# A change to a kernel

A Trainium2 kernel in Tile for eight cores. Each change is traced through the code before it is run; then its result is given, and at the end why.

## The inputs

From the reference program:

~~~python
kernel_name = 'mk_adaln_d1_jaxref_r8_efa4a6'
~~~

The reference program's inputs, by name, type and shape, before any split over the cores:

~~~text
L0_attn_x: bfloat16 [2, 1024, 256]
L0_attn_g_norm: bfloat16 [256]
L0_attn_Wq: bfloat16 [256, 2048]
L0_attn_Wkv: bfloat16 [256, 256]
L0_attn_Wout: bfloat16 [2048, 256]
L0_attn_g_out: bfloat16 [256]
L0_ffn_router_w: bfloat16 [8, 256]
L0_ffn_w1: bfloat16 [8, 352, 256]
L0_ffn_w2: bfloat16 [8, 256, 176]
L0_c: bfloat16 [2, 256]
L0_wmod: bfloat16 [256, 1536]
~~~

## The kernel

This version passes the check below.

~~~python
import concourse.tile as tile
import concourse.bass as bass
from concourse import mybir
from concourse.masks import make_identity
BF = mybir.dt.bfloat16
F16 = mybir.dt.float16
F32 = mybir.dt.float32
U32 = mybir.dt.uint32
AF = mybir.ActivationFunctionType
OP = mybir.AluOpType
AX = mybir.AxisListType
ET = mybir.EngineType
_ALL = ("core_a", "core_b", "hbm")
GROUPS = [list(range(8))]
def input_shard_spec():
    return {
        "L0_attn_x": (None, _ALL, None),
        "L0_ffn_w1": (_ALL, None, None),
        "L0_ffn_w2": (_ALL, None, None),
    }
def kernel(tc, ins, outs):
    nc = tc.nc
    from contextlib import ExitStack
    with ExitStack() as ctx:
        sb = ctx.enter_context(tc.sbuf_pool(name="sb", bufs=1))
        wk = ctx.enter_context(tc.sbuf_pool(name="wk", bufs=2))
        dram = ctx.enter_context(tc.tile_pool(name="dram", bufs=1, space=bass.MemoryType.DRAM))
        psS = ctx.enter_context(tc.psum_pool(name="psS", bufs=3))
        psO = ctx.enter_context(tc.psum_pool(name="psO", bufs=3))
        psM = ctx.enter_context(tc.psum_pool(name="psM", bufs=2))
        every = [sb.tile([128, 8, 258], F16, name=f"every{b}") for b in range(2)]
        W1 = sb.tile([128, 4, 1408], BF, name="W1")
        W2d = dram.tile([8, 2, 88, 256], BF, name="W2d")
        fall = [sb.tile([128, 8, 256], BF, name=f"fall{b}") for b in range(2)]
        ctx.enter_context(tc.manual_schedule(engines={ET.PE, ET.Activation, ET.DVE, ET.Pool, ET.SP}))
        cc = ctx.enter_context(tc.collective(
            replica_groups=GROUPS, sems=6,
            shared_outs=[every[0][:], every[1][:], W1[:], W2d[:], fall[0][:], fall[1][:]]))
        _body(tc, nc, ins, outs[0], sb, wk, psS, psO, psM, every, W1, W2d, fall, cc)
def _body(tc, nc, ins, out, sb, wk, psS, psO, psM, every, W1, W2d, fall, cc):
    x_d, wmod_d, c_d = ins["L0_attn_x"], ins["L0_wmod"], ins["L0_c"]
    V, S, G, PE = nc.vector, nc.scalar, nc.gpsimd, nc.tensor
    def pm(shape, dt=F32, name="pm"):
        return psM.tile(shape, dt, tag="pm", name=name)
    def pS(shape, dt=F32, name="s"):
        return psS.tile(shape, dt, tag="s", name=name)
    def pO(shape, dt=F32, name="o"):
        return psO.tile(shape, dt, tag="o", name=name)
    cT = sb.tile([128, 2, 2], BF, name="cT")
    for b in range(2):
        nc.sync.dma_start(out=cT[:, b, :], in_=c_d[b].rearrange("(k p) -> p k", p=128))
    x = sb.tile([128, 2, 256], BF, name="x")
    nc.scalar.dma_start(out=x[:], in_=x_d.rearrange("b p c -> p b c"))
    wm0 = sb.tile([128, 2, 512], BF, name="wm0")
    wmr = wmod_d.rearrange("(k p) n -> p k n", p=128)
    nc.sync.dma_start(out=wm0[:], in_=wmr[:, :, 0:512])
    gn = sb.tile([128, 2], BF, name="gn")
    nc.sync.dma_start(out=gn[:], in_=ins["L0_attn_g_norm"].rearrange("(k p) -> p k", p=128))
    wkv = sb.tile([128, 2, 256], BF, name="wkv")
    nc.sync.dma_start(out=wkv[:], in_=ins["L0_attn_Wkv"].rearrange("(k p) n -> p k n", p=128))
    wq = sb.tile([128, 2, 2048], BF, name="wq")
    wqr = ins["L0_attn_Wq"].rearrange("(k p) n -> p k n", p=128)
    for i in range(2):
        nc.sync.dma_start(out=wq[:, :, 1024 * i:1024 * i + 1024], in_=wqr[:, :, 1024 * i:1024 * i + 1024])
    w1o = sb.tile([88, 4, 256], BF, name="w1o")
    nc.sync.dma_start(out=w1o[:], in_=ins["L0_ffn_w1"][0].rearrange("(t p) c -> p t c", p=88))
    w2o = sb.tile([128, 2, 176], BF, name="w2o")
    nc.sync.dma_start(out=w2o[:], in_=ins["L0_ffn_w2"][0].rearrange("(t p) c -> p t c", p=128))
    rw8 = sb.tile([8, 256], BF, name="rw8")
    nc.sync.dma_start(out=rw8[:], in_=ins["L0_ffn_router_w"][:, :])
    gob = sb.tile([128, 256], BF, name="gob")
    nc.sync.dma_start(out=gob[:], in_=ins["L0_attn_g_out"][:].partition_broadcast(128))
    mhalf = sb.tile([128, 4], F32, name="mhalf")
    V.memset(mhalf[:], -0.5)
    dz = sb.tile([128, 512], BF, name="dz")
    V.memset(dz[:], 0.0)
    send = [sb.tile([128, 258], F16, name=f"send{b}") for b in range(2)]
    for b in range(2):
        V.memset(send[b][:, 256:258], 1.0)
    warm = sb.tile([128, 1], F32, name="warm")
    S.activation(out=warm[:], in_=dz[:, 0:1], func=AF.Tanh)
    idb = sb.tile([128, 128], BF, name="idb")
    make_identity(nc, idb[:])
    idh = sb.tile([128, 128], F16, name="idh")
    V.tensor_copy(idh[:], idb[:])
    iota8 = sb.tile([128, 8], F32, name="iota8")
    G.iota(iota8[:], [[1, 8]], base=0, channel_multiplier=0, allow_small_or_imprecise_dtypes=True)
    dps = pS([128, 512], name="dummy")
    def dummies(n, w=512):
        for _ in range(n):
            PE.matmul(dps[:, 0:w], dz[:, 0:128], dz[:, 0:w], start=True, stop=True)
    dummies(8)
    th = sb.tile([128, 2, 2], F32, name="th")
    S.activation(out=th[:], in_=cT[:], func=AF.Tanh, scale=0.5)
    chc = sb.tile([128, 2, 2], F32, name="chc")
    V.tensor_scalar(chc[:], cT[:], 0.5, None, OP.mult)
    sc = sb.tile([128, 2, 2], F16, name="sc")
    V.scalar_tensor_tensor(sc[:], th[:], 1.0, chc[:], OP.add, OP.mult)
    def stats(src, name):
        st = sb.tile([128, 6], F32, name="st_" + name)
        V.bn_stats(st[:], src)
        mv = sb.tile([128, 2], F32, name="mv_" + name)
        V.bn_aggr(mv[:], st[:])
        return mv
    def rsq(out_ap, src, eps, eng=V):
        n = src.shape[-1]
        e = wk.tile([128, n], F32, name="rsq_e", bufs=6)
        eng.tensor_scalar(e[:], src, eps, None, OP.add)
        G.tensor_tensor(out_ap, e[:], mhalf[:, 0:n], OP.pow)
    r1 = [sb.tile([128, 1], F32, name=f"r1_{b}") for b in range(2)]
    xc = [sb.tile([128, 256], F32, name=f"xc{b}") for b in range(2)]
    for b in range(2):
        mv = stats(x[:, b, :], f"h1_{b}")
        rsq(r1[b][:], mv[:, 1:2], 1e-5)
        V.tensor_scalar(xc[b][:], x[:, b, :], mv[:, 0:1], None, OP.subtract)
    gnf = sb.tile([128, 2], F32, name="gnf")
    V.tensor_copy(gnf[:], gn[:])
    def mod_mm(dst, b, w, col):
        for k in range(2):
            PE.matmul(dst, sc[:, b, k:k + 1].to_broadcast([128, 128]), w[:, k, col:col + dst.shape[-1]],
                      start=(k == 0), stop=(k == 1))
    CA = [None, None]
    SA = [None, None]
    for b in range(2):
        CA[b] = pO([128, 256], name=f"ca{b}")
        mod_mm(CA[b][:], b, wm0, 256)
        SA[b] = pO([128, 256], name=f"sa{b}") if b == 0 else pS([128, 256], name="sa1")
        mod_mm(SA[b][:], b, wm0, 0)
    dummies(5, 256)
    xnT = [sb.tile([128, 2, 128], F16, name=f"xnT{b}") for b in range(2)]
    epsk = [sb.tile([128, 1], F32, name=f"epsk{b}") for b in range(2)]
    epsq = [sb.tile([128, 1], F32, name=f"epsq{b}") for b in range(2)]
    r2 = [sb.tile([128, 1], F32, name=f"r2_{b}") for b in range(2)]
    def head_xn(b):
        z = sb.tile([128, 256], F32, name=f"z{b}")
        V.scalar_tensor_tensor(z[:], CA[b][:], 1.0, xc[b][:], OP.add, OP.mult)
        h = sb.tile([128, 256], F32, name=f"h{b}")
        hs = sb.tile([128, 1], F32, name=f"hs{b}")
        V.scalar_tensor_tensor(h[:], z[:], r1[b][:], SA[b][:], OP.mult, OP.add, accum_out=hs[:])
        V.tensor_scalar(hs[:], hs[:], 1.0 / 256, None, OP.mult)
        xn = sb.tile([128, 256], F16, name=f"xn{b}")
        V.tensor_scalar(xn[:], h[:], hs[:], None, OP.subtract)
        tp = pm([128, 2, 128], F16, name="xnT_ps")
        for k in range(2):
            PE.transpose(tp[:, k, :], xn[:, k * 128:(k + 1) * 128], idh[:])
        V.tensor_scalar(xnT[b][:, 0, :], tp[:, 0, :], gnf[:, 0:1], None, OP.mult)
        S.activation(out=xnT[b][:, 1, :], in_=tp[:, 1, :], func=AF.Copy, scale=gnf[:, 1:2])
        mv = stats(h[:], f"h2_{b}")
        rsq(r2[b][:], mv[:, 1:2], 1e-5)
        V.tensor_scalar(epsk[b][:], mv[:, 1:2], 1e-5, 6.25e-14, OP.add, OP.mult)
        V.tensor_scalar(epsq[b][:], mv[:, 1:2], 1e-5, 2.0 ** -12 * 1e-12, OP.add, OP.mult)
    def head_kv1(b):
        kv = pm([128, 256], name="kv_ps")
        for k in range(2):
            PE.matmul(kv[:], xnT[b][:, k, :], wkv[:, k, :], start=(k == 0), stop=(k == 1))
        sqk = sb.tile([128, 128], F32, name=f"sqk{b}")
        ssk = sb.tile([128, 1], F32, name=f"ssk{b}")
        S.activation(out=sqk[:], in_=kv[:, 0:128], func=AF.Square, scale=0.25, accum_out=ssk[:])
        rk = sb.tile([128, 1], F32, name=f"rk{b}")
        rsq(rk[:], ssk[:], epsk[b][:], G)
        V.tensor_scalar(send[b][:, 128:256], kv[:, 128:256], r2[b][:], None, OP.mult)
        return kv, rk
    def head_kv2(b, kv, rk):
        kn = sb.tile([128, 128], F16, name=f"kn{b}")
        V.tensor_scalar(kn[:], kv[:, 0:128], rk[:], None, OP.mult)
        kt = pm([128, 128], F16, name="kT_ps")
        PE.transpose(kt[:], kn[:], idh[:])
        V.tensor_copy(send[b][:, 0:128], kt[:])
    def head_send(b):
        cc.remote_dma_broadcast_einops(every[b][:], send[b][:], remote_sem=cc.sems[b], repeat="R p f -> S p R f")
        cc.wait_inc(cc.sems[b], 16, acquire=[every[b][:]])
    qT = [sb.tile([128, 16, 128], F16, name=f"qT{b}") for b in range(2)]
    def q_chunk(b, j, alloc):
        qp = alloc([128, 4, 128], name="q_ps")
        for k in range(2):
            PE.matmul(qp[:], xnT[b][:, k, :], wq[:, k, j * 512:(j + 1) * 512], start=(k == 0), stop=(k == 1))
        yield
        ss = wk.tile([128, 4], F32, name="ss", bufs=4)
        sq = wk.tile([128, 4, 128], F32, name="sq")
        for h in range(4):
            S.activation(out=sq[:, h, :], in_=qp[:, h, :], func=AF.Square, scale=0.25, accum_out=ss[:, h:h + 1])
            if h % 2 == 1:
                yield
        r = wk.tile([128, 4], F32, name="rq", bufs=4)
        rsq(r[:], ss[:], epsq[b][:], G)
        yield
        yield
        qn = wk.tile([128, 4, 128], F16, name="qn", bufs=3)
        V.tensor_tensor(qn[:], qp[:], r[:].unsqueeze(2).to_broadcast([128, 4, 128]), OP.mult)
        yield
        yield
        tp = pm([128, 4, 128], F16, name="qT_ps")
        for h in range(4):
            PE.transpose(tp[:, h, :], qn[:, h, :], idh[:])
        yield
        V.tensor_copy(qT[b][:, 4 * j:4 * j + 4, :], tp[:])
        yield
    def run(g, n=99):
        for _ in range(n):
            if next(g, 0) == 0:
                return
    head_xn(0)
    kvA = head_kv1(0)
    q0 = q_chunk(0, 0, pO)
    run(q0, 4)
    q1 = q_chunk(0, 1, pO)
    run(q1, 1)
    head_kv2(0, *kvA)
    head_send(0)
    run(q0)
    run(q1)
    head_xn(1)
    q2 = q_chunk(0, 2, pO)
    run(q2, 4)
    kvB = head_kv1(1)
    q3 = q_chunk(0, 3, pO)
    run(q3, 4)
    head_kv2(1, *kvB)
    head_send(1)
    run(q2)
    run(q3)
    wm1 = sb.tile([128, 2, 1024], BF, name="wm1")
    nc.sync.dma_start(out=wm1[:], in_=wmr[:, :, 512:1536])
    wo = sb.tile([128, 16, 256], BF, name="wo")
    nc.sync.dma_start(out=wo[:], in_=ins["L0_attn_Wout"].rearrange("(k p) n -> p k n", p=128))
    w1t = sb.tile([128, 2, 352], BF, name="w1t")
    w2t = sb.tile([88, 2, 256], BF, name="w2t")
    W2 = sb.tile([128, 11, 256], BF, name="W2")
    esel = sb.tile([128, 1408], F16, name="esel")
    wpad = [sb.tile([128, 128], F16, name=f"wpad{b}") for b in range(2)]
    rwT = sb.tile([128, 2, 8], BF, name="rwT")
    def expert_prep():
        p1 = pm([128, 2, 352], BF, name="w1_ps")
        for k in range(2):
            for t in range(4):
                PE.transpose(p1[:, k, t * 88:(t + 1) * 88], w1o[:, t, k * 128:(k + 1) * 128], idb[0:88, 0:88])
        yield
        V.tensor_copy(w1t[:], p1[:])
        p2 = pm([88, 2, 256], BF, name="w2_ps")
        for t in range(2):
            for hh in range(2):
                PE.transpose(p2[:, t, hh * 128:(hh + 1) * 128], w2o[:, hh, t * 88:(t + 1) * 88], idb[:])
        yield
        V.tensor_copy(w2t[:], p2[:])
        rt = pm([128, 2, 8], BF, name="rw_ps")
        for k in range(2):
            PE.transpose(rt[:, k, :], rw8[:, k * 128:(k + 1) * 128], idb[0:8, 0:8])
        yield
        V.tensor_copy(rwT[:], rt[:])
        cc.remote_dma_broadcast_einops(
            W1[:].rearrange("p a (r i) -> p a r i", r=8), w1t[:].rearrange("p k (a i) -> p (k a) i", a=2),
            remote_sem=cc.sems[2], repeat="R p a i -> S p a R i")
        cc.remote_dma_broadcast_einops(
            W2d[:], w2t[:], remote_sem=cc.sems[3], repeat="R p t h -> S R t p h")
        cc.wait_inc(cc.sems[2], 16, acquire=[W1[:]])
        cc.wait_inc(cc.sems[3], 16, acquire=[W2d[:]])
        nc.sync.dma_start(out=W2[:], in_=W2d[:].rearrange("r t p h -> (r t p) h").rearrange("(m q) h -> q m h", q=128))
        yield
    def esel_prep():
        for b in range(2):
            G.memset(wpad[b][:], 0.0)
        G.memset(esel[:], 1.0)
        yield
        yield
        G.affine_select(out=esel[:], in_=esel[:], pattern=[[1, 1408]], compare_op=OP.is_ge, fill=0.0, base=0, channel_multiplier=-176)
        yield
        yield
        G.affine_select(out=esel[:], in_=esel[:], pattern=[[-1, 1408]], compare_op=OP.is_ge, fill=0.0, base=175, channel_multiplier=176)
        yield
    G1 = sb.tile([128, 2, 256], F32, name="G1")
    CB = sb.tile([128, 2, 256], F32, name="CB")
    SB = sb.tile([128, 2, 256], F32, name="SB")
    GB = sb.tile([128, 2, 256], F32, name="GB")
    gof = sb.tile([128, 256], F32, name="gof")
    def floor_sign(dst, src):
        s = wk.tile([128, 256], F32, name="fs_s")
        G.tensor_scalar(s[:], src, 0.0, 2.0, OP.is_ge, OP.mult)
        yield
        G.tensor_scalar(s[:], s[:], -1.0, None, OP.add)
        yield
        a = wk.tile([128, 256], F32, name="fs_a")
        G.tensor_tensor(a[:], src, s[:], OP.mult)
        yield
        G.tensor_scalar(a[:], a[:], 0.25, None, OP.max)
        yield
        G.tensor_tensor(dst, a[:], s[:], OP.mult)
        yield
    def mod_late(b):
        gt = wk.tile([128, 256], F32, name="gt")
        m = pm([128, 512], name="m1")
        mod_mm(m[:], b, wm1, 0)
        yield
        S.activation(out=gt[:], in_=m[:, 0:256], func=AF.Copy)
        yield
        S.activation(out=SB[:, b, :], in_=m[:, 256:512], func=AF.Copy)
        yield from floor_sign(G1[:, b, :], gt[:])
        G.tensor_tensor(G1[:, b, :], G1[:, b, :], gof[:], OP.mult)
        gt = wk.tile([128, 256], F32, name="gt")
        m = pm([128, 512], name="m2")
        mod_mm(m[:], b, wm1, 512)
        yield
        S.activation(out=CB[:, b, :], in_=m[:, 0:256], func=AF.Copy, bias=1.0)
        yield
        S.activation(out=gt[:], in_=m[:, 256:512], func=AF.Copy)
        yield from floor_sign(GB[:, b, :], gt[:])
    OT = [sb.tile([128, 16, 128], F16, name=f"OT{b}") for b in range(2)]
    Y = [None, None]
    def outproj(b, heads):
        for h in heads:
            PE.matmul(Y[b][:], OT[b][:, h, :], wo[:, h, :], start=(h == 0), stop=(h == 15))
    def group_post(b, g, o):
        on = wk.tile([128, 4, 128], F16, name="on")
        for i in range(2):
            rl = wk.tile([128, 2, 1], F32, name="rl")
            V.reciprocal(rl[:], o[i][:, :, 128:129])
            V.tensor_tensor(on[:, 2 * i:2 * i + 2, :], o[i][:, :, 0:128], rl[:].to_broadcast([128, 2, 128]), OP.mult)
        yield
        yield
        tp = pm([128, 4, 128], F16, name="oT_ps")
        for h in range(4):
            PE.transpose(tp[:, h, :], on[:, h, :], idh[:])
        yield
        V.tensor_copy(OT[b][:, 4 * g:4 * g + 4, :], tp[:])
        yield
        if b == 1:
            if g == 0:
                Y[1] = pm([128, 256], name="y_ps1")
            outproj(1, range(4 * g, 4 * g + 4))
            yield
    X1 = sb.tile([128, 2, 256], F32, name="X1")
    hT = [sb.tile([128, 2, 128], F16, name=f"hT{b}") for b in range(2)]
    wT = [sb.tile([128, 128], F16, name=f"wT{b}") for b in range(2)]
    def post_ln(b):
        y = Y[b]
        mv = stats(y[:], f"o1_{b}")
        r = sb.tile([128, 1], F32, name=f"ro1_{b}")
        rsq(r[:], mv[:, 1:2], 1e-5)
        t = wk.tile([128, 256], F32, name="t_o")
        V.scalar_tensor_tensor(t[:], y[:], mv[:, 0:1], G1[:, b, :], OP.subtract, OP.mult)
        yield
        yield
        V.scalar_tensor_tensor(X1[:, b, :], t[:], r[:], x[:, b, :], OP.mult, OP.add)
        mv2 = stats(X1[:, b, :], f"o2_{b}")
        rr = sb.tile([128, 1], F32, name=f"ro2_{b}")
        rsq(rr[:], mv2[:, 1:2], 1e-5)
        t2 = wk.tile([128, 256], F32, name="t_o2")
        V.scalar_tensor_tensor(t2[:], X1[:, b, :], mv2[:, 0:1], CB[:, b, :], OP.subtract, OP.mult)
        yield
        yield
        h = wk.tile([128, 256], F16, name="h_o")
        V.scalar_tensor_tensor(h[:], t2[:], rr[:], SB[:, b, :], OP.mult, OP.add)
        yield
        tp = pm([128, 2, 128], F16, name="hT_ps")
        for k in range(2):
            PE.transpose(tp[:, k, :], h[:, k * 128:(k + 1) * 128], idh[:])
        yield
        S.activation(out=hT[b][:], in_=tp[:], func=AF.Copy)
        yield
    def router(b):
        lp = pm([128, 8], name="lg_ps")
        for k in range(2):
            PE.matmul(lp[:], hT[b][:, k, :], rwT[:, k, :], start=(k == 0), stop=(k == 1))
        yield
        lg = wk.tile([128, 8], F32, name="lg")
        V.tensor_copy(lg[:], lp[:])
        m8 = wk.tile([128, 8], F32, name="m8")
        i8 = wk.tile([128, 8], U32, name="i8")
        V.max_with_indices(m8[:], i8[:], lg[:])
        d = wk.tile([128, 1], F32, name="dlt")
        V.tensor_tensor(d[:], m8[:, 0:1], m8[:, 1:2], OP.subtract)
        i8f = wk.tile([128, 2], F32, name="i8f")
        V.tensor_copy(i8f[:], i8[:, 0:2])
        yield
        tt = wk.tile([128, 1], F32, name="tt")
        S.activation(out=tt[:], in_=d[:], func=AF.Tanh, scale=0.5)
        yield
        pp = wk.tile([128, 2], F32, name="pp")
        V.tensor_scalar(pp[:, 0:1], tt[:], 0.25, 0.25, OP.mult, OP.add)
        V.tensor_scalar(pp[:, 1:2], tt[:], -0.25, 0.25, OP.mult, OP.add)
        wa = wk.tile([128, 8], F32, name="wa")
        V.tensor_scalar(wa[:], iota8[:], i8f[:, 0:1], pp[:, 0:1], OP.is_equal, OP.mult)
        wb = wk.tile([128, 8], F32, name="wb")
        V.tensor_scalar(wb[:], iota8[:], i8f[:, 1:2], pp[:, 1:2], OP.is_equal, OP.mult)
        V.tensor_tensor(wpad[b][:, 0:8], wa[:], wb[:], OP.add)
        yield
        wp = pm([128, 128], F16, name="wT_ps")
        PE.transpose(wp[:], wpad[b][:], idh[:])
        V.tensor_copy(wT[b][:], wp[:])
        yield
    act = [sb.tile([128, 11, 128], BF, name=f"act{b}") for b in range(2)]
    def moe_gu(b, m0, n):
        gp = pS([128, 4, 128], name="g_ps")
        for i in range(n):
            for k in range(2):
                PE.matmul(gp[:, i, :], W1[:, 2 * k, (m0 + i) * 128:(m0 + i + 1) * 128], hT[b][:, k, :],
                          start=(k == 0 and i == 0), stop=(k == 1 and i == n - 1), skip_group_check=True)
        t = wk.tile([128, 4, 128], F32, name="mt", bufs=3)
        S.activation(out=t[:, 0:n, :], in_=gp[:, 0:n, :], func=AF.Tanh, scale=0.5)
        up = pS([128, 4, 128], name="u_ps")
        for i in range(n):
            for k in range(2):
                PE.matmul(up[:, i, :], W1[:, 2 * k + 1, (m0 + i) * 128:(m0 + i + 1) * 128], hT[b][:, k, :],
                          start=(k == 0 and i == 0), stop=(k == 1 and i == n - 1), skip_group_check=True)
        return gp, up, t
    def moe_w(b, m0, n, gp, up, t):
        wp = pO([128, 4, 128], name="w_ps")
        for i in range(n):
            PE.matmul(wp[:, i, :], esel[:, (m0 + i) * 128:(m0 + i + 1) * 128], wT[b][:],
                      start=(i == 0), stop=(i == n - 1), skip_group_check=True)
        s1 = wk.tile([128, 4, 128], BF, name="s1", bufs=3)
        V.scalar_tensor_tensor(s1[:, 0:n, :], t[:, 0:n, :], 1.0, gp[:, 0:n, :], OP.add, OP.mult)
        wr = wk.tile([128, 4, 128], BF, name="wr", bufs=3)
        S.activation(out=wr[:, 0:n, :], in_=wp[:, 0:n, :], func=AF.Copy)
        u1 = wk.tile([128, 4, 128], BF, name="u1", bufs=3)
        V.tensor_tensor(u1[:, 0:n, :], up[:, 0:n, :], wr[:, 0:n, :], OP.mult)
        V.tensor_tensor(act[b][:, m0:m0 + n, :], s1[:, 0:n, :], u1[:, 0:n, :], OP.mult)
    CH = [(0, 4), (4, 4), (8, 3)]
    def down(b):
        y2 = pO([128, 256], name="y2_ps")
        for m in range(11):
            PE.matmul(y2[:], act[b][:, m, :], W2[:, m, :], start=(m == 0), stop=(m == 10))
        t = wk.tile([128, 256], F32, name="t_f")
        V.tensor_tensor(t[:], y2[:], GB[:, b, :], OP.mult)
        fin = sb.tile([128, 256], BF, name=f"fin{b}")
        V.tensor_tensor(fin[:], t[:], X1[:, b, :], OP.add)
        cc.remote_dma_broadcast_einops(fall[b][:], fin[:], remote_sem=cc.sems[4 + b], repeat="R p f -> S p R f")
        cc.wait_inc(cc.sems[4 + b], 16, acquire=[fall[b][:]])
        nc.sync.dma_start(out=out[b].rearrange("(r p) c -> p r c", p=128), in_=fall[b][:])
    steps = [(b, g, kb) for b in range(2) for g in range(4) for kb in range(8)]
    N = len(steps)
    P = [None] * N
    def qk(i):
        b, g, kb = steps[i]
        s = pS([128, 4, 128], name="s")
        PE.matmul(s[:], every[b][:, kb, 0:128], qT[b][:, 4 * g:4 * g + 4, :], start=True, stop=True)
        p = wk.tile([128, 4, 128], BF, name="p", bufs=4)
        S.activation(out=p[:], in_=s[:], func=AF.Exp)
        P[i] = p
    def chain(*gs):
        for g in gs:
            yield from g
    def post_a():
        Y[0] = pm([128, 256], name="y_ps0")
        for q in range(4):
            outproj(0, range(4 * q, 4 * q + 4))
            yield
        yield from post_ln(0)
        yield from router(0)
    V.tensor_copy(gof[:], gob[:])
    starts = {
        0: [chain(expert_prep(), q_chunk(1, 0, pm), q_chunk(1, 1, pm), q_chunk(1, 2, pm), q_chunk(1, 3, pm))],
        3: [esel_prep()],
        12: [chain(mod_late(0), mod_late(1))],
        36: [post_a()],
    }
    active = []
    qk(0)
    qk(1)
    o = None
    for i in range(N):
        b, g, kb = steps[i]
        if i + 2 < N:
            qk(i + 2)
        if kb == 0:
            o = [pO([128, 2, 129], name=f"o{j}") for j in range(2)]
        for h in range(4):
            PE.matmul(o[h // 2][:, h % 2, :], P[i][:, h, :], every[b][:, kb, 128:257],
                      start=(kb == 0 and h % 2 == 0), stop=(kb == 7 and h % 2 == 1), skip_group_check=True)
        if kb == 7:
            active.insert(0, group_post(b, g, o))
        active += starts.get(i, [])
        for f in list(active):
            if next(f, 0) == 0:
                active.remove(f)
    fl = chain(*active, post_ln(1))
    for m0, n in CH:
        a = moe_gu(0, m0, n)
        run(fl, 4)
        moe_w(0, m0, n, *a)
        run(fl, 2)
    down(0)
    run(fl)
    rt = router(1)
    for m0, n in CH:
        run(rt, 2)
        a = moe_gu(1, m0, n)
        if m0 == 0:
            run(rt)
        moe_w(1, m0, n, *a)
    down(1)
~~~

## The check

Each version is built for the chip and then run in the instruction-level simulator with its race detector on. The run must end, and the outputs must be finite and agree with the reference within bounds. A version can fail by a data race, a semaphore race, a deadlock, NaN or inf, wrong values, a read of memory that it has not written, or a refusal by the build. The simulator fills memory that was never written with NaN and refuses most reads of bytes that still belong to an earlier tile. Tile gives a tile its slot at its first write; tiles of one tag take their slots in the order in which the code first writes them, while other ready work may be reordered; a deadlock over slots is found when the kernel is built.

## Change 1, to the kernel above

~~~diff
--- before.py
+++ after.py
@@ -46,11 +46,10 @@
         return psS.tile(shape, dt, tag="s", name=name)
     def pO(shape, dt=F32, name="o"):
         return psO.tile(shape, dt, tag="o", name=name)
+    x = sb.tile([128, 2, 256], BF, name="x")
+    nc.sync.dma_start(out=x[:], in_=x_d.rearrange("b p c -> p b c"))
     cT = sb.tile([128, 2, 2], BF, name="cT")
-    for b in range(2):
-        nc.sync.dma_start(out=cT[:, b, :], in_=c_d[b].rearrange("(k p) -> p k", p=128))
-    x = sb.tile([128, 2, 256], BF, name="x")
-    nc.scalar.dma_start(out=x[:], in_=x_d.rearrange("b p c -> p b c"))
+    nc.scalar.dma_start(out=cT[:], in_=c_d.rearrange("b (k p) -> p b k", p=128))
     wm0 = sb.tile([128, 2, 512], BF, name="wm0")
     wmr = wmod_d.rearrange("(k p) n -> p k n", p=128)
     nc.sync.dma_start(out=wm0[:], in_=wmr[:, :, 0:512])
@@ -70,10 +69,10 @@
     nc.sync.dma_start(out=rw8[:], in_=ins["L0_ffn_router_w"][:, :])
     gob = sb.tile([128, 256], BF, name="gob")
     nc.sync.dma_start(out=gob[:], in_=ins["L0_attn_g_out"][:].partition_broadcast(128))
+    dz = sb.tile([128, 512], BF, name="dz")
+    V.memset(dz[:], 0.0)
     mhalf = sb.tile([128, 4], F32, name="mhalf")
     V.memset(mhalf[:], -0.5)
-    dz = sb.tile([128, 512], BF, name="dz")
-    V.memset(dz[:], 0.0)
     send = [sb.tile([128, 258], F16, name=f"send{b}") for b in range(2)]
     for b in range(2):
         V.memset(send[b][:, 256:258], 1.0)
@@ -89,32 +88,32 @@
     def dummies(n, w=512):
         for _ in range(n):
             PE.matmul(dps[:, 0:w], dz[:, 0:128], dz[:, 0:w], start=True, stop=True)
-    dummies(8)
+    dummies(6)
+    def stats(src, name):
+        st = sb.tile([128, 6], F32, name="st_" + name)
+        V.bn_stats(st[:], src)
+        mv = sb.tile([128, 2], F32, name="mv_" + name)
+        V.bn_aggr(mv[:], st[:])
+        return mv
+    def rsq(out_ap, src, eps):
+        n = src.shape[-1]
+        e = wk.tile([128, n], F32, name="rsq_e", bufs=6)
+        V.tensor_scalar(e[:], src, eps, None, OP.add)
+        G.tensor_tensor(out_ap, e[:], mhalf[:, 0:n], OP.pow)
+    r1 = [sb.tile([128, 1], F32, name=f"r1_{b}") for b in range(2)]
+    xc = [sb.tile([128, 256], F32, name=f"xc{b}") for b in range(2)]
+    def x_stats(b):
+        mv = stats(x[:, b, :], f"h1_{b}")
+        rsq(r1[b][:], mv[:, 1:2], 1e-5)
+        return mv
+    mv = x_stats(0)
     th = sb.tile([128, 2, 2], F32, name="th")
     S.activation(out=th[:], in_=cT[:], func=AF.Tanh, scale=0.5)
     chc = sb.tile([128, 2, 2], F32, name="chc")
     V.tensor_scalar(chc[:], cT[:], 0.5, None, OP.mult)
     sc = sb.tile([128, 2, 2], F16, name="sc")
     V.scalar_tensor_tensor(sc[:], th[:], 1.0, chc[:], OP.add, OP.mult)
-    def stats(src, name):
-        st = sb.tile([128, 6], F32, name="st_" + name)
-        V.bn_stats(st[:], src)
-        mv = sb.tile([128, 2], F32, name="mv_" + name)
-        V.bn_aggr(mv[:], st[:])
-        return mv
-    def rsq(out_ap, src, eps, eng=V):
-        n = src.shape[-1]
-        e = wk.tile([128, n], F32, name="rsq_e", bufs=6)
-        eng.tensor_scalar(e[:], src, eps, None, OP.add)
-        G.tensor_tensor(out_ap, e[:], mhalf[:, 0:n], OP.pow)
-    r1 = [sb.tile([128, 1], F32, name=f"r1_{b}") for b in range(2)]
-    xc = [sb.tile([128, 256], F32, name=f"xc{b}") for b in range(2)]
-    for b in range(2):
-        mv = stats(x[:, b, :], f"h1_{b}")
-        rsq(r1[b][:], mv[:, 1:2], 1e-5)
-        V.tensor_scalar(xc[b][:], x[:, b, :], mv[:, 0:1], None, OP.subtract)
-    gnf = sb.tile([128, 2], F32, name="gnf")
-    V.tensor_copy(gnf[:], gn[:])
+    V.tensor_scalar(xc[0][:], x[:, 0, :], mv[:, 0:1], None, OP.subtract)
     def mod_mm(dst, b, w, col):
         for k in range(2):
             PE.matmul(dst, sc[:, b, k:k + 1].to_broadcast([128, 128]), w[:, k, col:col + dst.shape[-1]],
@@ -126,63 +125,70 @@
         mod_mm(CA[b][:], b, wm0, 256)
         SA[b] = pO([128, 256], name=f"sa{b}") if b == 0 else pS([128, 256], name="sa1")
         mod_mm(SA[b][:], b, wm0, 0)
-    dummies(5, 256)
-    xnT = [sb.tile([128, 2, 128], F16, name=f"xnT{b}") for b in range(2)]
+    dummies(6, 256)
+    xnT = [[sb.tile([128, 128], F16, name=f"xnT{b}{k}") for k in range(2)] for b in range(2)]
     epsk = [sb.tile([128, 1], F32, name=f"epsk{b}") for b in range(2)]
     epsq = [sb.tile([128, 1], F32, name=f"epsq{b}") for b in range(2)]
     r2 = [sb.tile([128, 1], F32, name=f"r2_{b}") for b in range(2)]
-    def head_xn(b):
-        z = sb.tile([128, 256], F32, name=f"z{b}")
-        V.scalar_tensor_tensor(z[:], CA[b][:], 1.0, xc[b][:], OP.add, OP.mult)
-        h = sb.tile([128, 256], F32, name=f"h{b}")
-        hs = sb.tile([128, 1], F32, name=f"hs{b}")
-        V.scalar_tensor_tensor(h[:], z[:], r1[b][:], SA[b][:], OP.mult, OP.add, accum_out=hs[:])
-        V.tensor_scalar(hs[:], hs[:], 1.0 / 256, None, OP.mult)
-        xn = sb.tile([128, 256], F16, name=f"xn{b}")
-        V.tensor_scalar(xn[:], h[:], hs[:], None, OP.subtract)
+    z = [sb.tile([128, 256], F32, name=f"z{b}") for b in range(2)]
+    hh = [sb.tile([128, 256], F32, name=f"h{b}") for b in range(2)]
+    hs = [sb.tile([128, 1], F32, name=f"hs{b}") for b in range(2)]
+    xn = [sb.tile([128, 256], F16, name=f"xn{b}") for b in range(2)]
+    def z_op(b):
+        V.scalar_tensor_tensor(z[b][:], CA[b][:], 1.0, xc[b][:], OP.add, OP.mult)
+    def h_op(b):
+        V.scalar_tensor_tensor(hh[b][:], z[b][:], r1[b][:], SA[b][:], OP.mult, OP.add, accum_out=hs[b][:])
+    def hs_op(b):
+        V.tensor_scalar(hs[b][:], hs[b][:], 1.0 / 256, None, OP.mult)
+    def xn_op(b):
+        V.tensor_scalar(xn[b][:], hh[b][:], hs[b][:], None, OP.subtract)
+    gnf = sb.tile([128, 2], F32, name="gnf")
+    def xnT_op(b):
         tp = pm([128, 2, 128], F16, name="xnT_ps")
         for k in range(2):
-            PE.transpose(tp[:, k, :], xn[:, k * 128:(k + 1) * 128], idh[:])
-        V.tensor_scalar(xnT[b][:, 0, :], tp[:, 0, :], gnf[:, 0:1], None, OP.mult)
-        S.activation(out=xnT[b][:, 1, :], in_=tp[:, 1, :], func=AF.Copy, scale=gnf[:, 1:2])
-        mv = stats(h[:], f"h2_{b}")
+            PE.transpose(tp[:, k, :], xn[b][:, k * 128:(k + 1) * 128], idh[:])
+        V.tensor_scalar(xnT[b][0][:], tp[:, 0, :], gnf[:, 0:1], None, OP.mult)
+        S.activation(out=xnT[b][1][:], in_=tp[:, 1, :], func=AF.Copy, scale=gnf[:, 1:2])
+    def h_stats(b):
+        mv = stats(hh[b][:], f"h2_{b}")
         rsq(r2[b][:], mv[:, 1:2], 1e-5)
         V.tensor_scalar(epsk[b][:], mv[:, 1:2], 1e-5, 6.25e-14, OP.add, OP.mult)
         V.tensor_scalar(epsq[b][:], mv[:, 1:2], 1e-5, 2.0 ** -12 * 1e-12, OP.add, OP.mult)
-    def head_kv1(b):
-        kv = pm([128, 256], name="kv_ps")
-        for k in range(2):
-            PE.matmul(kv[:], xnT[b][:, k, :], wkv[:, k, :], start=(k == 0), stop=(k == 1))
+    KV = [None, None]
+    RK = [sb.tile([128, 1], F32, name=f"rk{b}") for b in range(2)]
+    ssk = [sb.tile([128, 1], F32, name=f"ssk{b}") for b in range(2)]
+    kn = [sb.tile([128, 128], F16, name=f"kn{b}") for b in range(2)]
+    def kv_mm(b):
+        KV[b] = pm([128, 256], name="kv_ps")
+        for k in range(2):
+            PE.matmul(KV[b][:], xnT[b][k][:], wkv[:, k, :], start=(k == 0), stop=(k == 1))
         sqk = sb.tile([128, 128], F32, name=f"sqk{b}")
-        ssk = sb.tile([128, 1], F32, name=f"ssk{b}")
-        S.activation(out=sqk[:], in_=kv[:, 0:128], func=AF.Square, scale=0.25, accum_out=ssk[:])
-        rk = sb.tile([128, 1], F32, name=f"rk{b}")
-        rsq(rk[:], ssk[:], epsk[b][:], G)
-        V.tensor_scalar(send[b][:, 128:256], kv[:, 128:256], r2[b][:], None, OP.mult)
-        return kv, rk
-    def head_kv2(b, kv, rk):
-        kn = sb.tile([128, 128], F16, name=f"kn{b}")
-        V.tensor_scalar(kn[:], kv[:, 0:128], rk[:], None, OP.mult)
+        S.activation(out=sqk[:], in_=KV[b][:, 0:128], func=AF.Square, scale=0.25, accum_out=ssk[b][:])
+    def v_op(b):
+        V.tensor_scalar(send[b][:, 128:256], KV[b][:, 128:256], r2[b][:], None, OP.mult)
+    def kn_op(b):
+        V.tensor_scalar(kn[b][:], KV[b][:, 0:128], RK[b][:], None, OP.mult)
+    def kT_op(b):
         kt = pm([128, 128], F16, name="kT_ps")
-        PE.transpose(kt[:], kn[:], idh[:])
+        PE.transpose(kt[:], kn[b][:], idh[:])
         V.tensor_copy(send[b][:, 0:128], kt[:])
     def head_send(b):
         cc.remote_dma_broadcast_einops(every[b][:], send[b][:], remote_sem=cc.sems[b], repeat="R p f -> S p R f")
         cc.wait_inc(cc.sems[b], 16, acquire=[every[b][:]])
-    qT = [sb.tile([128, 16, 128], F16, name=f"qT{b}") for b in range(2)]
-    def q_chunk(b, j, alloc):
+    qT = [[sb.tile([128, 4, 128], F16, name=f"qT{b}{j}") for j in range(4)] for b in range(2)]
+    def q_mm(b, j, alloc):
         qp = alloc([128, 4, 128], name="q_ps")
         for k in range(2):
-            PE.matmul(qp[:], xnT[b][:, k, :], wq[:, k, j * 512:(j + 1) * 512], start=(k == 0), stop=(k == 1))
-        yield
+            PE.matmul(qp[:], xnT[b][k][:], wq[:, k, j * 512:(j + 1) * 512], start=(k == 0), stop=(k == 1))
+        return qp
+    def q_rest(b, j, qp):
+        sq = wk.tile([128, 4, 128], BF, name="sq")
+        S.activation(out=sq[:], in_=qp[:], func=AF.Square, scale=0.25)
         ss = wk.tile([128, 4], F32, name="ss", bufs=4)
-        sq = wk.tile([128, 4, 128], F32, name="sq")
-        for h in range(4):
-            S.activation(out=sq[:, h, :], in_=qp[:, h, :], func=AF.Square, scale=0.25, accum_out=ss[:, h:h + 1])
-            if h % 2 == 1:
-                yield
+        V.tensor_reduce(ss[:], sq[:], axis=AX.X, op=OP.add)
         r = wk.tile([128, 4], F32, name="rq", bufs=4)
-        rsq(r[:], ss[:], epsq[b][:], G)
+        rsq(r[:], ss[:], epsq[b][:])
+        yield
         yield
         yield
         qn = wk.tile([128, 4, 128], F16, name="qn", bufs=3)
@@ -193,36 +199,74 @@
         for h in range(4):
             PE.transpose(tp[:, h, :], qn[:, h, :], idh[:])
         yield
-        V.tensor_copy(qT[b][:, 4 * j:4 * j + 4, :], tp[:])
-        yield
+        V.tensor_copy(qT[b][j][:], tp[:])
+        yield
+    def q_chunk(b, j):
+        qp = q_mm(b, j, pm)
+        yield
+        yield from q_rest(b, j, qp)
     def run(g, n=99):
         for _ in range(n):
             if next(g, 0) == 0:
                 return
-    head_xn(0)
-    kvA = head_kv1(0)
-    q0 = q_chunk(0, 0, pO)
-    run(q0, 4)
-    q1 = q_chunk(0, 1, pO)
-    run(q1, 1)
-    head_kv2(0, *kvA)
+    z_op(0)
+    mv = x_stats(1)
+    h_op(0)
+    V.tensor_copy(gnf[:], gn[:])
+    hs_op(0)
+    V.tensor_scalar(xc[1][:], x[:, 1, :], mv[:, 0:1], None, OP.subtract)
+    xn_op(0)
+    z_op(1)
+    xnT_op(0)
+    h_stats(0)
+    kv_mm(0)
+    q0 = q_mm(0, 0, pS)
+    ss = sb.tile([128, 4], F32, name="ss0")
+    sq = sb.tile([128, 4, 128], BF, name="sq0")
+    rq = sb.tile([128, 4], F32, name="rq0")
+    qn = sb.tile([128, 4, 128], F16, name="qn0")
+    for h in range(4):
+        S.activation(out=sq[:, h, :], in_=q0[:, h, :], func=AF.Square, scale=0.25, accum_out=ss[:, h:h + 1])
+    h_op(1)
+    rsq(RK[0][:], ssk[0][:], epsk[0][:])
+    v_op(0)
+    hs_op(1)
+    kn_op(0)
+    kT_op(0)
     head_send(0)
-    run(q0)
-    run(q1)
-    head_xn(1)
-    q2 = q_chunk(0, 2, pO)
-    run(q2, 4)
-    kvB = head_kv1(1)
-    q3 = q_chunk(0, 3, pO)
-    run(q3, 4)
-    head_kv2(1, *kvB)
-    head_send(1)
-    run(q2)
-    run(q3)
+    q1 = q_mm(0, 1, pO)
+    for i in range(2):
+        rsq(rq[:, 2 * i:2 * i + 2], ss[:, 2 * i:2 * i + 2], epsq[0][:])
+    xn_op(1)
+    qt0 = pm([128, 4, 128], F16, name="qT_ps")
+    dummies(4, 256)
+    for i in range(2):
+        V.tensor_tensor(qn[:, 2 * i:2 * i + 2, :], q0[:, 2 * i:2 * i + 2, :],
+                        rq[:, 2 * i:2 * i + 2].unsqueeze(2).to_broadcast([128, 2, 128]), OP.mult)
+        for h in range(2 * i, 2 * i + 2):
+            PE.transpose(qt0[:, h, :], qn[:, h, :], idh[:])
+    V.tensor_copy(qT[0][0][:], qt0[:])
     wm1 = sb.tile([128, 2, 1024], BF, name="wm1")
+    V.memset(wm1[0:1, 0, 0:1], 0.0)
     nc.sync.dma_start(out=wm1[:], in_=wmr[:, :, 512:1536])
+    def head_b():
+        xnT_op(1)
+        yield
+        h_stats(1)
+        yield
+        kv_mm(1)
+        yield
+        rsq(RK[1][:], ssk[1][:], epsk[1][:])
+        v_op(1)
+        yield
+        kn_op(1)
+        yield
+        kT_op(1)
+        head_send(1)
+        V.memset(wo[0:1, 0, 0:1], 0.0)
+        nc.sync.dma_start(out=wo[:], in_=ins["L0_attn_Wout"].rearrange("(k p) n -> p k n", p=128))
+        yield
     wo = sb.tile([128, 16, 256], BF, name="wo")
-    nc.sync.dma_start(out=wo[:], in_=ins["L0_attn_Wout"].rearrange("(k p) n -> p k n", p=128))
     w1t = sb.tile([128, 2, 352], BF, name="w1t")
     w2t = sb.tile([88, 2, 256], BF, name="w2t")
     W2 = sb.tile([128, 11, 256], BF, name="W2")
@@ -273,36 +317,27 @@
     GB = sb.tile([128, 2, 256], F32, name="GB")
     gof = sb.tile([128, 256], F32, name="gof")
     def floor_sign(dst, src):
+        u = wk.tile([128, 256], F32, name="fs_u")
+        V.tensor_scalar(u[:], src, -0.25, 0.25, OP.max, OP.min)
         s = wk.tile([128, 256], F32, name="fs_s")
-        G.tensor_scalar(s[:], src, 0.0, 2.0, OP.is_ge, OP.mult)
-        yield
-        G.tensor_scalar(s[:], s[:], -1.0, None, OP.add)
-        yield
-        a = wk.tile([128, 256], F32, name="fs_a")
-        G.tensor_tensor(a[:], src, s[:], OP.mult)
-        yield
-        G.tensor_scalar(a[:], a[:], 0.25, None, OP.max)
-        yield
-        G.tensor_tensor(dst, a[:], s[:], OP.mult)
+        V.tensor_scalar(s[:], src, 0.0, 0.5, OP.is_ge, OP.mult)
+        yield
+        V.tensor_tensor(u[:], src, u[:], OP.subtract)
+        yield
+        V.scalar_tensor_tensor(dst, s[:], -0.25, u[:], OP.add, OP.add)
         yield
     def mod_late(b):
-        gt = wk.tile([128, 256], F32, name="gt")
         m = pm([128, 512], name="m1")
         mod_mm(m[:], b, wm1, 0)
         yield
-        S.activation(out=gt[:], in_=m[:, 0:256], func=AF.Copy)
-        yield
         S.activation(out=SB[:, b, :], in_=m[:, 256:512], func=AF.Copy)
-        yield from floor_sign(G1[:, b, :], gt[:])
+        yield from floor_sign(G1[:, b, :], m[:, 0:256])
         G.tensor_tensor(G1[:, b, :], G1[:, b, :], gof[:], OP.mult)
-        gt = wk.tile([128, 256], F32, name="gt")
         m = pm([128, 512], name="m2")
         mod_mm(m[:], b, wm1, 512)
         yield
         S.activation(out=CB[:, b, :], in_=m[:, 0:256], func=AF.Copy, bias=1.0)
-        yield
-        S.activation(out=gt[:], in_=m[:, 256:512], func=AF.Copy)
-        yield from floor_sign(GB[:, b, :], gt[:])
+        yield from floor_sign(GB[:, b, :], m[:, 256:512])
     OT = [sb.tile([128, 16, 128], F16, name=f"OT{b}") for b in range(2)]
     Y = [None, None]
     def outproj(b, heads):
@@ -322,11 +357,6 @@
         yield
         V.tensor_copy(OT[b][:, 4 * g:4 * g + 4, :], tp[:])
         yield
-        if b == 1:
-            if g == 0:
-                Y[1] = pm([128, 256], name="y_ps1")
-            outproj(1, range(4 * g, 4 * g + 4))
-            yield
     X1 = sb.tile([128, 2, 256], F32, name="X1")
     hT = [sb.tile([128, 2, 128], F16, name=f"hT{b}") for b in range(2)]
     wT = [sb.tile([128, 128], F16, name=f"wT{b}") for b in range(2)]
@@ -361,64 +391,85 @@
         for k in range(2):
             PE.matmul(lp[:], hT[b][:, k, :], rwT[:, k, :], start=(k == 0), stop=(k == 1))
         yield
-        lg = wk.tile([128, 8], F32, name="lg")
-        V.tensor_copy(lg[:], lp[:])
         m8 = wk.tile([128, 8], F32, name="m8")
         i8 = wk.tile([128, 8], U32, name="i8")
-        V.max_with_indices(m8[:], i8[:], lg[:])
+        V.max_with_indices(m8[:], i8[:], lp[:])
         d = wk.tile([128, 1], F32, name="dlt")
         V.tensor_tensor(d[:], m8[:, 0:1], m8[:, 1:2], OP.subtract)
         i8f = wk.tile([128, 2], F32, name="i8f")
         V.tensor_copy(i8f[:], i8[:, 0:2])
-        yield
         tt = wk.tile([128, 1], F32, name="tt")
         S.activation(out=tt[:], in_=d[:], func=AF.Tanh, scale=0.5)
         yield
-        pp = wk.tile([128, 2], F32, name="pp")
-        V.tensor_scalar(pp[:, 0:1], tt[:], 0.25, 0.25, OP.mult, OP.add)
-        V.tensor_scalar(pp[:, 1:2], tt[:], -0.25, 0.25, OP.mult, OP.add)
-        wa = wk.tile([128, 8], F32, name="wa")
-        V.tensor_scalar(wa[:], iota8[:], i8f[:, 0:1], pp[:, 0:1], OP.is_equal, OP.mult)
-        wb = wk.tile([128, 8], F32, name="wb")
-        V.tensor_scalar(wb[:], iota8[:], i8f[:, 1:2], pp[:, 1:2], OP.is_equal, OP.mult)
-        V.tensor_tensor(wpad[b][:, 0:8], wa[:], wb[:], OP.add)
+        e1 = wk.tile([128, 8], F32, name="e1")
+        V.tensor_scalar(e1[:], iota8[:], i8f[:, 0:1], 0.25, OP.is_equal, OP.mult)
+        e2 = wk.tile([128, 8], F32, name="e2")
+        V.tensor_scalar(e2[:], iota8[:], i8f[:, 1:2], 0.25, OP.is_equal, OP.mult)
+        ed = wk.tile([128, 8], F32, name="ed")
+        V.tensor_tensor(ed[:], e1[:], e2[:], OP.subtract)
+        es = wk.tile([128, 8], F32, name="es")
+        V.tensor_tensor(es[:], e1[:], e2[:], OP.add)
+        V.scalar_tensor_tensor(wpad[b][:, 0:8], ed[:], tt[:], es[:], OP.mult, OP.add)
         yield
         wp = pm([128, 128], F16, name="wT_ps")
         PE.transpose(wp[:], wpad[b][:], idh[:])
         V.tensor_copy(wT[b][:], wp[:])
         yield
     act = [sb.tile([128, 11, 128], BF, name=f"act{b}") for b in range(2)]
-    def moe_gu(b, m0, n):
-        gp = pS([128, 4, 128], name="g_ps")
-        for i in range(n):
-            for k in range(2):
-                PE.matmul(gp[:, i, :], W1[:, 2 * k, (m0 + i) * 128:(m0 + i + 1) * 128], hT[b][:, k, :],
-                          start=(k == 0 and i == 0), stop=(k == 1 and i == n - 1), skip_group_check=True)
+    wr = sb.tile([128, 11, 128], BF, name="wr")
+    def moe_a():
+        for m0, n in CH:
+            wp = pm([128, 4, 128], name="w_ps")
+            for i in range(n):
+                PE.matmul(wp[:, i, :], esel[:, (m0 + i) * 128:(m0 + i + 1) * 128], wT[0][:],
+                          start=(i == 0), stop=(i == n - 1), skip_group_check=True)
+            S.activation(out=wr[:, m0:m0 + n, :], in_=wp[:, 0:n, :], func=AF.Copy)
+            for j0 in range(m0, m0 + n, 2):
+                c = min(2, m0 + n - j0)
+                gu = pm([128, 2, 2, 128], name="gu_ps")
+                for a in range(2):
+                    for i in range(c):
+                        for k in range(2):
+                            PE.matmul(gu[:, a, i, :], W1[:, 2 * k + a, (j0 + i) * 128:(j0 + i + 1) * 128], hT[0][:, k, :],
+                                      start=(k == 0 and i == 0 and a == 0), stop=(k == 1 and i == c - 1 and a == 1),
+                                      skip_group_check=True)
+                yield
+                t = wk.tile([128, 2, 128], F32, name="ta", bufs=3)
+                S.activation(out=t[:, 0:c, :], in_=gu[:, 0, 0:c, :], func=AF.Tanh, scale=0.5)
+                s1 = wk.tile([128, 2, 128], BF, name="sa_", bufs=3)
+                V.scalar_tensor_tensor(s1[:, 0:c, :], t[:, 0:c, :], 1.0, gu[:, 0, 0:c, :], OP.add, OP.mult)
+                yield
+                u1 = wk.tile([128, 2, 128], BF, name="ua_", bufs=3)
+                V.tensor_tensor(u1[:, 0:c, :], gu[:, 1, 0:c, :], wr[:, j0:j0 + c, :], OP.mult)
+                V.tensor_tensor(act[0][:, j0:j0 + c, :], s1[:, 0:c, :], u1[:, 0:c, :], OP.mult)
+    CH = [(0, 4), (4, 4), (8, 3)]
+    def moe_gu(b, m0, n, alloc_g, alloc_u):
+        gp = alloc_g([128, 4, 128], name="g_ps")
+        up = alloc_u([128, 4, 128], name="u_ps")
+        for a, dst in enumerate((gp, up)):
+            for i in range(n):
+                for k in range(2):
+                    PE.matmul(dst[:, i, :], W1[:, 2 * k + a, (m0 + i) * 128:(m0 + i + 1) * 128], hT[b][:, k, :],
+                              start=(k == 0 and i == 0), stop=(k == 1 and i == n - 1), skip_group_check=True)
         t = wk.tile([128, 4, 128], F32, name="mt", bufs=3)
         S.activation(out=t[:, 0:n, :], in_=gp[:, 0:n, :], func=AF.Tanh, scale=0.5)
-        up = pS([128, 4, 128], name="u_ps")
-        for i in range(n):
-            for k in range(2):
-                PE.matmul(up[:, i, :], W1[:, 2 * k + 1, (m0 + i) * 128:(m0 + i + 1) * 128], hT[b][:, k, :],
-                          start=(k == 0 and i == 0), stop=(k == 1 and i == n - 1), skip_group_check=True)
         return gp, up, t
-    def moe_w(b, m0, n, gp, up, t):
-        wp = pO([128, 4, 128], name="w_ps")
+    def moe_s(m0, n, gp, up, t):
+        s1 = wk.tile([128, 4, 128], F32, name="s1", bufs=3)
+        V.scalar_tensor_tensor(s1[:, 0:n, :], t[:, 0:n, :], 1.0, gp[:, 0:n, :], OP.add, OP.mult)
+        m1 = wk.tile([128, 4, 128], BF, name="m1_", bufs=3)
+        V.tensor_tensor(m1[:, 0:n, :], s1[:, 0:n, :], up[:, 0:n, :], OP.mult)
+        return m1
+    def moe_w(b, m0, n, alloc):
+        wp = alloc([128, 4, 128], name="w_ps")
         for i in range(n):
             PE.matmul(wp[:, i, :], esel[:, (m0 + i) * 128:(m0 + i + 1) * 128], wT[b][:],
                       start=(i == 0), stop=(i == n - 1), skip_group_check=True)
-        s1 = wk.tile([128, 4, 128], BF, name="s1", bufs=3)
-        V.scalar_tensor_tensor(s1[:, 0:n, :], t[:, 0:n, :], 1.0, gp[:, 0:n, :], OP.add, OP.mult)
-        wr = wk.tile([128, 4, 128], BF, name="wr", bufs=3)
-        S.activation(out=wr[:, 0:n, :], in_=wp[:, 0:n, :], func=AF.Copy)
-        u1 = wk.tile([128, 4, 128], BF, name="u1", bufs=3)
-        V.tensor_tensor(u1[:, 0:n, :], up[:, 0:n, :], wr[:, 0:n, :], OP.mult)
-        V.tensor_tensor(act[b][:, m0:m0 + n, :], s1[:, 0:n, :], u1[:, 0:n, :], OP.mult)
-    CH = [(0, 4), (4, 4), (8, 3)]
-    def down(b):
-        y2 = pO([128, 256], name="y2_ps")
-        for m in range(11):
+        return wp
+    def down_mm(b, y2, m0, n):
+        for m in range(m0, m0 + n):
             PE.matmul(y2[:], act[b][:, m, :], W2[:, m, :], start=(m == 0), stop=(m == 10))
+    def fin_op(b, y2):
         t = wk.tile([128, 256], F32, name="t_f")
         V.tensor_tensor(t[:], y2[:], GB[:, b, :], OP.mult)
         fin = sb.tile([128, 256], BF, name=f"fin{b}")
@@ -432,7 +483,7 @@
     def qk(i):
         b, g, kb = steps[i]
         s = pS([128, 4, 128], name="s")
-        PE.matmul(s[:], every[b][:, kb, 0:128], qT[b][:, 4 * g:4 * g + 4, :], start=True, stop=True)
+        PE.matmul(s[:], every[b][:, kb, 0:128], qT[b][g][:], start=True, stop=True)
         p = wk.tile([128, 4, 128], BF, name="p", bufs=4)
         S.activation(out=p[:], in_=s[:], func=AF.Exp)
         P[i] = p
@@ -446,11 +497,12 @@
             yield
         yield from post_ln(0)
         yield from router(0)
+        yield from moe_a()
     V.tensor_copy(gof[:], gob[:])
     starts = {
-        0: [chain(expert_prep(), q_chunk(1, 0, pm), q_chunk(1, 1, pm), q_chunk(1, 2, pm), q_chunk(1, 3, pm))],
-        3: [esel_prep()],
-        12: [chain(mod_late(0), mod_late(1))],
+        0: [q_rest(0, 1, q1), head_b()],
+        8: [chain(*(q_chunk(*bj) for bj in ((0, 2), (0, 3), (1, 0), (1, 1), (1, 2), (1, 3)))), esel_prep()],
+        14: [chain(expert_prep(), mod_late(0), mod_late(1))],
         36: [post_a()],
     }
     active = []
@@ -472,19 +524,41 @@
         for f in list(active):
             if next(f, 0) == 0:
                 active.remove(f)
-    fl = chain(*active, post_ln(1))
+    last, *others = active
+    for f in others:
+        run(f)
+    Y[1] = pO([128, 256], name="y_ps1")
+    outproj(1, range(12))
+    run(last)
+    outproj(1, range(12, 16))
+    y2 = pS([128, 256], name="y2_ps")
+    ln = post_ln(1)
+    run(ln, 1)
+    down_mm(0, y2, 0, 11)
+    run(ln, 2)
+    fin_op(0, y2)
+    dps2 = pS([128, 512], name="dummy2")
+    for _ in range(5):
+        PE.matmul(dps2[:], dz[:, 0:128], dz[:], start=True, stop=True)
+    run(ln)
+    rt = router(1)
+    run(rt, 1)
+    al = [(pS, pS), (pO, pO), (pS, pO)]
+    gus = []
+    ms = []
+    for c, (m0, n) in enumerate(CH):
+        gus.append(moe_gu(1, m0, n, *al[c]))
+        if c == 0:
+            run(rt, 2)
+            ms.append(moe_s(m0, n, *gus[0]))
+    run(rt)
+    wps = []
+    y2 = pS([128, 256], name="y2_ps")
+    for c, (m0, n) in enumerate(CH):
+        if c:
+            ms.append(moe_s(m0, n, *gus[c]))
+        wps.append(moe_w(1, m0, n, pm))
+        V.tensor_tensor(act[1][:, m0:m0 + n, :], ms[c][:, 0:n, :], wps[c][:, 0:n, :], OP.mult)
     for m0, n in CH:
-        a = moe_gu(0, m0, n)
-        run(fl, 4)
-        moe_w(0, m0, n, *a)
-        run(fl, 2)
-    down(0)
-    run(fl)
-    rt = router(1)
-    for m0, n in CH:
-        run(rt, 2)
-        a = moe_gu(1, m0, n)
-        if m0 == 0:
-            run(rt)
-        moe_w(1, m0, n, *a)
-    down(1)
+        down_mm(1, y2, m0, n)
+    fin_op(1, y2)
~~~

### Trace

1. The diff, hunk by hunk.
 - Loads: `x` moves to the sync queue. `cT` becomes one scalar-queue DMA.
 - `dz` is memset before `mhalf`. `dummies(8)` becomes 6, on `dps` in psS.
 - `rsq` loses its `eng` argument. `x_stats` is new, and `xc[1]` is made later.
 - `xnT` and `qT` become lists: `qT[b][j]`, each `[128, 4, 128]`.
 - The head is cut into `z_op` to `kT_op`. `q_chunk` is split into `q_mm` and `q_rest`.
 - Batch 0 chunk 0 runs straight through; the rest goes into `starts`.
 - `wm1` and `wo` get a one-element memset before their DMA.
 - `floor_sign`, `mod_late`, `router` and the MoE functions are rewritten; `moe_a` is new.
 - `starts` becomes {0, 8, 14, 36}. `esel_prep` goes beside the chain of six chunks.
 - The tail after the loop is rewritten over psS, psO and psM.

2. Loads. `c_d.rearrange("b (k p) -> p b k", p=128)` gives `[128, 2, 2]`, matching `cT`. `gnf` is copied from `gn` before `xnT_op(0)` reads it. These close.

3. Head PSUM, three psS slots. `dummy`, `sa1` and `q0` fill them. `dummies(4, 256)` still writes `dps`, but `qk(0)` comes after it. In psO, `ca0`, `sa0`, `ca1` fill three; `q1` takes the slot that `z_op(0)` frees, and `o0`, `o1` follow `h_op(0)` and `z_op(1)`. In psM: `xnT_ps`, `kv_ps`, `kT_ps`, `qT_ps`; the last waits for `kn_op(0)`, issued earlier. No cycle here.

4. `max_with_indices(m8[:], i8[:], lp[:])` now reads PSUM. The Trainium skill's PSUM page lets VectorE take one tensor input from PSUM, and this is one. `u1` in `moe_a` has one PSUM input and `wr` in SBUF. `s1` reads `gu` from PSUM and `t` from SBUF. In the tail, `ms` is SBUF and `wps` is PSUM. All legal.

5. `floor_sign` algebra. For src ≥ 0.25: u = src − 0.25, s − 0.25 = 0.25, sum = src. For src = 0.1: u = 0, sum = 0.25. For src = −0.1: u = 0, s = 0, sum = −0.25. It matches the old formula. In the router, the first expert gets 0.25·(1 + tt) and the second 0.25·(1 − tt), as before.

6. Are the `qT` pieces written before `qk` reads them? The writer is `V.tensor_copy(qT[b][j][:], tp[:])` in `q_rest`. Its segments are: (1) Square, reduce and `rsq`; (2) empty; (3) empty; (4) `qn`; (5) empty; (6) transposes; (7) the copy. The three yields after `rsq` are one added and two kept. The copy therefore runs on the seventh `next`.

7. The loop calls `qk(i + 2)` at the top of trip i and steps `active` at the bottom. `starts[0]` contains `q_rest(0, 1, q1)`: segment 1 at the bottom of i=0, segment 4 at i=3, segment 6 at i=5, segment 7 at i=6. The reader is `qk(8)`, with `steps[8] = (0, 1, 0)`, which reads `qT[0][1]`; it is issued at the top of i=6. The read comes before the only write of that tile.

8. Does an earlier line fill `qT[0][1]`? The straight-line head writes `qT[0][0]` only. `run` is not called on `q_rest(0, 1, q1)` before the loop; the old `run(q0)` to `run(q3)` are removed. No memset covers it. Nothing closes this.

9. A middle trip. `starts[8]` begins `q_chunk(0, 2)`: `q_mm` at the bottom of i=8, segment 1 at i=9, the copy at i=15. `qk(16)` reads `qT[0][2]` at the top of i=14. The next chunk starts at i=16 and copies at i=23, while `qk(24)` reads at the top of i=22. The last, `q_chunk(1, 3)`, starts at i=48 and copies at i=55; `qk(56)` reads at the top of i=54. Every chunk after the first is written after its first reader.

10. Can scheduling turn this round? The engines are under `manual_schedule`. The transposes feeding the copy of `qT[0][1]` precede `qk(8)` on PE, but the copy itself is traced later, so the dependency recorded from read to write makes the write wait for the read. No edge makes this read wait for the copy.

11. `esel_prep` stands beside the chain of six chunks of eight `next` calls each, from i=8 to i=55, so its first segment is at i=8. `post_a` starts at i=36: four `outproj` trips, seven of `post_ln`, four of `router`, so `moe_a` begins near i=51 and reads `esel` after `esel_prep`. `router(0)` transposes all 128 columns of `wpad[0]` near i=50; the memset comes at i=8. This is no fault of the same kind.

12. psM crowding around i=16 to 26. `qp` is held from i=16 to i=20. `rt` is released by the `rwT` copy at i=17, which does not depend on `oT_ps`. `m1` begins at i=18 in the slot freed by the `OT` copy, and is released at i=20. No slot cycle appears in this stretch.

13. Weighing. The reads in steps 7 and 9 occur on every schedule, and the earliest is `qk(8)` on `qT[0][1]`. A NaN or a refusal over the unallocated tile could be its outward form, but the first event should be a read of memory with no writer before it. The forecast is a failure as an unwritten read.

Verdict before the run: it reads memory that it has not written, or goes out of bounds (chance of passing: 4 in 100).

### Result

The version read memory that it had not written, or went out of bounds.

~~~text
concourse.bass_interp.WorkerFailure: Worker process crashed during simulation: 1 (exit code 1), 2 (exit code 1), 3 (exit code 1), 4 (exit code 1), 5 (exit code 1), 6 (exit code 1), 7 (exit code 1), 8 (exit code 1)
Worker 1 raised RuntimeError: Attempt to read data for sbuf tensor qT01_231 (id: 65) accessed memory that's uninitialized
(The other workers' errors are in this exception's `raised`, and on stderr.)
~~~

## Trying a fix

Steps 6 and 7 found it: `qT01_231` is `qT[0][1]`, written on the seventh `next` of `q_rest` at i=6, after `qk(8)`. Step 9 gives the same slip for every later chunk. The repair shortens `q_rest` by two segments, which mends all of them.

~~~diff
--- before.py
+++ after.py
@@ -189,6 +189,4 @@
         r = wk.tile([128, 4], F32, name="rq", bufs=4)
         rsq(r[:], ss[:], epsq[b][:])
-        yield
-        yield
         yield
         qn = wk.tile([128, 4, 128], F16, name="qn", bufs=3)
~~~

The copies now fall at i=4, 13, 19, 25, 31, 37 and 43, the first two ahead of `qk(8)` at i=6 and `qk(16)` at i=14. `esel_prep` runs from i=8 to 12, before `router(0)` writes `wpad[0]` at i=49 and `moe_a` starts at i=51. Counted in code order, `psM` never holds more than two live tiles. The remaining risk lies in code not yet reached, such as bounds on the rewritten MoE tail. Chance of passing: 86 in 100.

The patched version passed the check.

The run confirms that the shorter `q_rest` passes the whole check, the tail included; it was not run on a chip. It tested the one hunk, which puts each copy before its first reader in the code, so that the read now waits for the copy. The patch gives up two empty trips between the `pow` in `rsq` and `qn`. Another place to mend is `starts`: begin the chunk chain sooner, and step `q_rest(0, 1, q1)` before the loop. There the `psM` slots would have to be counted again.

## Why change 1 failed

Tile takes its dependencies from the order in which the code is traced: a read traced before a tile's only write gets no edge from it, and the write waits for the read instead. `qk`, with its two-step lead, also stands in the original kernel, where `run(q0)` to `run(q3)` finished batch 0 before the loop.

The version was not run on a chip. By the same order, the scores of `qk(8)` would there be computed from whatever bytes SBUF held before the copy.

The trace in hindsight. The forecast of the failure was right, and steps 6 and 7 decided it. Step 9 holds on a recount, but the first run stopped before it could meet its faults.

The patched version has none of them: each chunk takes six `next` calls, so even the tightest copy, that of `q_chunk(0, 2)`, is traced one trip before its reader. The slot counts of steps 3 and 12 show no cycle, and the patched version, whose later chunks fall on other trips, was built without one.

To carry over. When straight-line work is turned into generators stepped once per loop trip, count the `next` calls up to each tile's write and compare that trip, and top against bottom of it, with the first reader, including any lookahead such as `qk(i + 2)`.
